# A change to a kernel

A Trainium2 kernel in Tile for eight cores. Each change is traced through the code before it is run; then its result is given, and at the end why.

## The inputs

The reference program's inputs, by name, type and shape, before any split over the cores:

~~~text
x: bfloat16 [64, 32, 256]
ctx_512: bfloat16 [64, 257, 128]
L0_xattn_Wq: bfloat16 [256, 1024]
L0_xattn_Wk: bfloat16 [128, 1024]
L0_xattn_Wv: bfloat16 [128, 1024]
L0_xattn_Wo: bfloat16 [1024, 256]
L0_xattn_bo: bfloat16 [256]
L0_attn_Wq: bfloat16 [256, 256]
L0_attn_bq: bfloat16 [256]
L0_attn_Wk: bfloat16 [256, 256]
L0_attn_bk: bfloat16 [256]
L0_attn_Wv: bfloat16 [256, 256]
L0_attn_bv: bfloat16 [256]
L0_attn_Wo: bfloat16 [256, 256]
L0_attn_bo: bfloat16 [256]
L0_attn_nrope_freq: bfloat16 [1]
L0_ffn_Wr: bfloat16 [8, 256]
L0_ffn_br: bfloat16 [8]
L0_ffn_Wl1: bfloat16 [8, 256, 1024]
L0_ffn_bl1: bfloat16 [8, 1024]
L0_ffn_Wl2: bfloat16 [8, 512, 256]
L0_ffn_bl2: bfloat16 [8, 256]
L0_ffn_biases_N: bfloat16 [8]
~~~

## The kernel

This version passes the check below.

~~~python
import math
import concourse.bass as bass
from concourse import mybir
F32 = mybir.dt.float32
BF16 = mybir.dt.bfloat16
U32 = mybir.dt.uint32
I32 = mybir.dt.int32
AF = mybir.ActivationFunctionType
OP = mybir.AluOpType
AX = mybir.AxisListType
NB = 8
NQ = 32
NK = 257
KT = [(0, 86), (86, 86), (172, 85)]
H = 16
NE = 8
def input_shard_spec():
    s8 = ("core_a", "core_b", "hbm")
    return {"x": (s8, None, None), "ctx_512": (s8, None, None)}
def kernel(tc, ins, outs):
    nc = tc.nc
    x_d, ctx_d = ins["x"], ins["ctx_512"]
    out_d = outs[0]
    P = 128
    import contextlib
    with contextlib.ExitStack() as es:
        wp = es.enter_context(tc.tile_pool(name="wp", bufs=1))
        wk = es.enter_context(tc.tile_pool(name="wk", bufs=2))
        ps = es.enter_context(tc.tile_pool(name="ps", bufs=1, space=bass.MemoryType.PSUM))
        def psS(shape, dt=F32, name="psS"):
            return ps.tile(shape, dt, tag="S", bufs=3, name=name)
        def psT(shape, dt=F32, name="psT"):
            return ps.tile(shape, dt, tag="T", bufs=2, name=name)
        def psO(shape, dt=F32, name="psO"):
            return ps.tile(shape, dt, tag="O", bufs=1, name=name)
        def psM(shape, dt=F32, name="psM", c=0):
            return ps.tile(shape, dt, tag=f"M{c}", bufs=1, name=name)
        frq = wp.tile([P, 1], BF16, name="frq")
        x_sb = wp.tile([P, 2, 256], BF16, name="x_sb")
        wk_sb = wp.tile([P, 1024], BF16, name="wk_sb")
        wq_sb = wp.tile([P, 2, 1024], BF16, name="wq_sb")
        ctx_sb = wp.tile([P, NB, 3, 128], BF16, name="ctx_sb")
        wv_sb = wp.tile([P, 1024], BF16, name="wv_sb")
        wo_sb = wp.tile([P, 8, 256], BF16, name="wo_sb")
        w2_sb = wp.tile([P, 2, 768], BF16, name="w2_sb")
        wo2_sb = wp.tile([P, 2, 256], BF16, name="wo2_sb")
        def load_ctx(eng, kt, hf):
            k0, kn = KT[kt]
            eng.dma_start(out=ctx_sb[:kn, 4 * hf:4 * hf + 4, kt, :], in_=ctx_d[4 * hf:4 * hf + 4, k0:k0 + kn, :].rearrange("b p c -> p b c"))
        brow = wp.tile([1, 256 + 768 + 256], BF16, name="brow")
        rrow = wp.tile([1, 2, 2 * NE], BF16, name="rrow")
        nc.vector.memset(rrow[:], 0.0)
        wr_sb = wp.tile([NE, 256], BF16, name="wr_sb")
        bl1_sb = wp.tile([64, 128], BF16, name="bl1_sb")
        bl2_sb = wp.tile([NE, 256], BF16, name="bl2_sb")
        nc.sync.dma_start(out=x_sb[:], in_=x_d[:, :, :].rearrange("b q d -> (b q) d").rearrange("(h p) d -> p h d", p=P))
        nc.scalar.dma_start(out=frq[:], in_=ins["L0_attn_nrope_freq"][:].unsqueeze(0).to_broadcast([P, 1]))
        nc.sync.dma_start(out=wq_sb[:], in_=ins["L0_xattn_Wq"].rearrange("(k p) n -> p k n", p=P))
        nc.scalar.dma_start(out=wk_sb[:], in_=ins["L0_xattn_Wk"][:, :])
        for kt in range(3):
            load_ctx(nc.sync, kt, 0)
        for kt in range(3):
            load_ctx(nc.sync, kt, 1)
        nc.sync.dma_start(out=wv_sb[:], in_=ins["L0_xattn_Wv"][:, :])
        nc.sync.dma_start(out=wo_sb[:], in_=ins["L0_xattn_Wo"].rearrange("(k p) n -> p k n", p=P))
        nc.sync.dma_start(out=brow[:, 0:256], in_=ins["L0_xattn_bo"][:].unsqueeze(0))
        for i, n in enumerate(["Wq", "Wk", "Wv"]):
            nc.sync.dma_start(out=w2_sb[:, :, i * 256:(i + 1) * 256], in_=ins["L0_attn_" + n].rearrange("(k p) n -> p k n", p=P))
        for off, n in [(256, "L0_attn_bq"), (512, "L0_attn_bk"), (768, "L0_attn_bv"), (1024, "L0_attn_bo")]:
            nc.sync.dma_start(out=brow[:, off:off + 256], in_=ins[n][:].unsqueeze(0))
        nc.sync.dma_start(out=wo2_sb[:], in_=ins["L0_attn_Wo"].rearrange("(k p) n -> p k n", p=P))
        nc.sync.dma_start(out=wr_sb[:], in_=ins["L0_ffn_Wr"][:, :])
        nc.sync.dma_start(out=bl1_sb[:], in_=ins["L0_ffn_bl1"].rearrange("e (k p) -> (e k) p", p=P))
        nc.sync.dma_start(out=rrow[:, 1, NE:2 * NE], in_=ins["L0_ffn_biases_N"][:].unsqueeze(0))
        for a in range(2):
            nc.sync.dma_start(out=rrow[:, 0, a * NE:(a + 1) * NE], in_=ins["L0_ffn_br"][:].unsqueeze(0))
        nc.sync.dma_start(out=bl2_sb[:], in_=ins["L0_ffn_bl2"][:, :])
        wl1_sb, wl2_sb = [], []
        for e in range(NE):
            a = wp.tile([P, 2, 1024], BF16, name=f"wl1_{e}")
            nc.sync.dma_start(out=a[:], in_=ins["L0_ffn_Wl1"][e].rearrange("(k p) n -> p k n", p=P))
            wl1_sb.append(a)
            b = wp.tile([P, 4, 256], BF16, name=f"wl2_{e}")
            nc.sync.dma_start(out=b[:], in_=ins["L0_ffn_Wl2"][e].rearrange("(k p) n -> p k n", p=P))
            wl2_sb.append(b)
        nc.scalar.preload_act_table_set("silu_and_others")
        def make_ident(t, n):
            nc.gpsimd.memset(t, 0.0)
            nc.gpsimd.affine_select(out=t, in_=t, compare_op=OP.not_equal, fill=1.0, base=0, pattern=[[-1, n]], channel_multiplier=1)
        warm = wp.tile([P, 512], BF16, name="warm")
        nc.vector.memset(warm[:], 0.0)
        idb = wp.tile([P, P], BF16, name="idb")
        make_ident(idb[:], P)
        mhalf = wp.tile([P, 2], F32, name="mhalf")
        nc.gpsimd.memset(mhalf[:], -0.5)
        iota_p = wp.tile([P, 1], I32, name="iota_p")
        nc.gpsimd.iota(iota_p[:], pattern=[[0, 1]], base=0, channel_multiplier=1)
        io8i = wp.tile([P, 16], I32, name="io8i")
        nc.gpsimd.iota(io8i[:], pattern=[[1, 16]], base=0, channel_multiplier=0)
        ones_r = wp.tile([1, P], BF16, name="ones_r")
        nc.gpsimd.memset(ones_r[:], 1.0)
        idf = wp.tile([P, P], F32, name="idf")
        make_ident(idf[:], P)
        Pts = []
        for i in range(3):
            t = wp.tile([P, 4, NK + 1], BF16, name=f"Pt{i}")
            nc.gpsimd.memset(t[:, :, NK:NK + 1], 0.0)
            Pts.append(t)
        def layernorm(src, out_ap, tagp):
            st = wk.tile([P, 6], F32, tag=tagp + "st", name="st")
            nc.vector.bn_stats(out=st[:], in_=src)
            mv = wk.tile([P, 2], F32, tag=tagp + "mv", name="mv")
            nc.vector.bn_aggr(out=mv[:], in_=st[:])
            ve = wk.tile([P, 1], F32, tag=tagp + "ve", name="ve")
            nc.vector.tensor_scalar(out=ve[:], in0=mv[:, 1:2], scalar1=1e-5, scalar2=None, op0=OP.add)
            rs = wk.tile([P, 1], F32, tag=tagp + "rs", name="rs")
            nc.gpsimd.tensor_tensor(out=rs[:], in0=ve[:], in1=mhalf[:, 0:1], op=OP.pow)
            yield
            nc.vector.tensor_scalar(out=out_ap, in0=src, scalar1=mv[:, 0:1], scalar2=rs[:, 0:1], op0=OP.subtract, op1=OP.mult)
        def mm(out, lhsT, rhs, start=True, stop=True):
            nc.tensor.matmul(out, lhsT, rhs, start=start, stop=stop)
        ENG = mybir.EngineType
        xn1T = wp.tile([P, 2, 2, P], BF16, name="xn1T")
        wkT = wp.tile([P, 8, P], BF16, name="wkT")
        ctxT = wp.tile([P, NB, NK + 1], BF16, name="ctxT")
        qT = wp.tile([P, 2, 8, P], BF16, name="qT")
        QT = wp.tile([P, NB, H, NQ], BF16, name="QT")
        mv1 = wp.tile([P, 2, 2], F32, name="mv1")
        ve1 = wp.tile([P, 2], F32, name="ve1")
        rs1 = wp.tile([P, 2], F32, name="rs1")
        pos_i = wp.tile([P, 1], I32, name="pos_i")
        posf = wp.tile([P, 1], F32, name="posf")
        io16 = wp.tile([P, 16], F32, name="io16")
        nexp = wp.tile([P, 16], F32, name="nexp")
        base_t = wp.tile([P, 1], F32, name="base_t")
        base_b = wp.tile([P, 16], F32, name="base_b")
        ang = wp.tile([P, 16], F32, name="ang")
        acs = wp.tile([P, 16], F32, name="acs")
        sn = wp.tile([P, 16], F32, name="sn")
        cs = wp.tile([P, 16], F32, name="cs")
        ropeC = wp.tile([P, 2, 16], F32, name="ropeC")
        ropeS = wp.tile([P, 2, 16], F32, name="ropeS")
        mask4f = wp.tile([P, 4], F32, name="mask4f")
        mask4 = wp.tile([P, 4, NQ], BF16, name="mask4")
        def ctx_tr(b):
            pt = psT([P, 3, 86], BF16, name="ctxps")
            for kt, (k0, kn) in enumerate(KT):
                nc.tensor.transpose(pt[:, kt, :kn], ctx_sb[:kn, b, kt, :], idb[:kn, :kn])
            nc.vector.tensor_copy(out=ctxT[:, b, 0:NK], in_=pt[:].rearrange("p a b -> p (a b)")[:, 0:NK])
        def xn_tr(hf):
            xn = wk.tile([P, 256], BF16, tag="xn1", name="xn1")
            nc.vector.tensor_scalar(out=xn[:], in0=x_sb[:, hf, :], scalar1=mv1[:, hf, 0:1], scalar2=rs1[:, hf:hf + 1], op0=OP.subtract, op1=OP.mult)
            pt = psM([P, 2, P], BF16, name="xn1ps")
            for k in range(2):
                nc.tensor.transpose(pt[:, k, :], xn[:, k * P:(k + 1) * P], idb[:])
            nc.vector.tensor_copy(out=xn1T[:, :, hf, :], in_=pt[:])
        def q_proj(hf, g):
            pq = psS([P, 4, P], name="pq")
            for i in range(4):
                for k in range(2):
                    mm(pq[:, i, :], wq_sb[:, k, (4 * g + i) * P:(4 * g + i + 1) * P], xn1T[:, k, hf, :], k == 0, k == 1)
            (nc.scalar.copy if g == 0 else nc.vector.tensor_copy)(out=qT[:, hf, 4 * g:4 * g + 4, :], in_=pq[:])
        def qk_proj(hf, g, par):
            pq = psS([P, 4, P], name="pq2")
            for i in range(4):
                mm(pq[:, i, :], wkT[par * 64:(par + 1) * 64, 4 * g + i, :], qT[par * 64:(par + 1) * 64, hf, 4 * g + i, :])
            dst = QT[:, 4 * hf:4 * hf + 4].rearrange("p b (k two) q -> p two k b q", two=2)[:, par, 4 * g:4 * g + 4]
            src = pq[:].rearrange("p i (b q) -> p i b q", q=NQ)
            if par == 0 and (g, hf) != (0, 0):
                nc.scalar.mul(out=dst, in_=src, mul=0.125)
            else:
                nc.vector.tensor_scalar(out=dst, in0=src, scalar1=0.125, scalar2=None, op0=OP.mult)
        def startup():
            wps = psM([P, 512], name="wps")
            for i in range(8):
                mm(wps[:], warm[:, 0:P], warm[:])
            for hf in range(2):
                st = wk.tile([P, 6], F32, tag="st1", name="st1")
                nc.vector.bn_stats(out=st[:], in_=x_sb[:, hf, :])
                nc.vector.bn_aggr(out=mv1[:, hf, :], in_=st[:])
            nc.vector.tensor_scalar(out=ve1[:], in0=mv1[:, :, 1], scalar1=1e-5, scalar2=None, op0=OP.add)
            nc.gpsimd.tensor_tensor(out=rs1[:], in0=ve1[:], in1=mhalf[:], op=OP.pow)
            nc.scalar.activation(out=base_t[:], in_=frq[:], func=AF.Tanh, scale=0.5)
            nc.vector.tensor_copy(out=io16[:], in_=io8i[:])
            nc.vector.tensor_scalar(out=nexp[:], in0=io16[:], scalar1=-1.0 / 16.0, scalar2=None, op0=OP.mult)
            nc.vector.tensor_scalar(out=base_b[:], in0=base_t[:].to_broadcast([P, 16]), scalar1=1700.0, scalar2=10000.0, op0=OP.mult, op1=OP.add)
            nc.gpsimd.tensor_tensor(out=ang[:], in0=base_b[:], in1=nexp[:], op=OP.pow)
            nc.vector.tensor_scalar(out=pos_i[:], in0=iota_p[:], scalar1=31, scalar2=None, op0=OP.bitwise_and)
            nc.vector.tensor_scalar(out=posf[:], in0=pos_i[:], scalar1=2.0 * math.pi / 31.0, scalar2=None, op0=OP.mult)
            xn_tr(0)
            pt = psT([P, 8, P], BF16, name="wkps")
            for k in range(8):
                nc.tensor.transpose(pt[:, k, :], wk_sb[:, k * P:(k + 1) * P], idb[:])
            q_proj(0, 0)
            nc.vector.tensor_copy(out=wkT[:], in_=pt[:])
            nc.vector.tensor_scalar(out=ang[:], in0=ang[:], scalar1=posf[:, 0:1], scalar2=-math.pi, op0=OP.mult, op1=OP.add)
            PI_ = 3.1415925
            nc.vector.tensor_scalar(out=ang[:], in0=ang[:], scalar1=PI_, scalar2=-PI_, op0=OP.min, op1=OP.max)
            nc.vector.tensor_scalar(out=acs[:], in0=ang[:], scalar1=-1.0, scalar2=None, op0=OP.mult)
            nc.vector.tensor_tensor(out=acs[:], in0=acs[:], in1=ang[:], op=OP.min)
            nc.vector.tensor_scalar(out=acs[:], in0=acs[:], scalar1=math.pi / 2, scalar2=None, op0=OP.add)
            nc.scalar.activation(out=sn[:], in_=ang[:], func=AF.Sin)
            nc.scalar.activation(out=cs[:], in_=acs[:], func=AF.Sin)
            nc.scalar.preload_act_table_set("exp_and_others")
            q_proj(0, 1)
            qk_proj(0, 0, 0)
            qk_proj(0, 0, 1)
            ctx_tr(0)
            qk_proj(0, 1, 0)
            qk_proj(0, 1, 1)
            ctx_tr(1)
        def late_consts():
            for i in range(2):
                nc.vector.tensor_scalar(out=ropeC[:, i, :], in0=cs[:], scalar1=-1.0, scalar2=None, op0=OP.mult)
            nc.vector.tensor_copy(out=ropeS[:, 0, :], in_=sn[:])
            nc.vector.tensor_scalar(out=ropeS[:, 1, :], in0=sn[:], scalar1=-1.0, scalar2=None, op0=OP.mult)
            nc.vector.tensor_reduce(out=mask4f[:], in_=idf[:].rearrange("p (b k) -> p b k", k=32), axis=AX.X, op=OP.add)
            nc.gpsimd.tensor_copy(out=mask4[:], in_=mask4f[:].unsqueeze(2).to_broadcast([P, 4, NQ]))
        x3all = wp.tile([P, 2, 8, 256], BF16, name="x3all")
        wrT = wp.tile([P, 2, 2, NE], BF16, name="wrT")
        bl1T = wp.tile([P, 64], F32, name="bl1T")
        def prep_router():
            pt = psM([P, 2, NE], BF16, name="wrps")
            for k in range(2):
                nc.tensor.transpose(pt[:, k, :], wr_sb[:, k * P:(k + 1) * P], idb[:NE, :NE])
            nc.vector.tensor_copy(out=wrT[:], in_=pt[:].unsqueeze(2).to_broadcast([P, 2, 2, NE]))
            pt = psM([P, 64], BF16, name="blps")
            nc.tensor.transpose(pt[:], bl1_sb[:], idb[:64, :64])
            nc.vector.tensor_copy(out=bl1T[:], in_=pt[:])
        ao = [wp.tile([P, 8, P], BF16, name=f"ao{hf}") for hf in range(2)]
        st = {}
        last_exp, pe_exp = [None], [None]
        def stB(b, t):
            hf, bb = divmod(b, 4)
            Pt = Pts[b % 3]
            if t == 0:
                st[b] = (wk.tile([P, 4], F32, tag="nm", bufs=3, name="nm"), wk.tile([P, 4], F32, tag="sm", bufs=3, name="sm"), wk.tile([P, 4], F32, tag="rc", bufs=3, name="rc"))
            nm, sm, rc = st[b]
            s = psS([P, NK], name="s")
            mm(s[:], QT[:, b, 4 * t:4 * t + 4, :].rearrange("p h q -> p (h q)"), ctxT[:, b, 0:NK])
            nc.vector.tensor_reduce(out=nm[:, t:t + 1], in_=s[:], axis=AX.X, op=OP.max, negate=True)
            last_exp[0] = nc.scalar.activation(out=Pt[:, t, 0:NK], in_=s[:], func=AF.Exp, bias=nm[:, t:t + 1], accum_out=sm[:, t:t + 1])
        def stN(b, u, eng=None):
            Pt = Pts[b % 3]
            nm, sm, rc = st[b]
            t = 2 * u
            nc.vector.reciprocal(out=rc[:, t:t + 2], in_=sm[:, t:t + 2])
            if eng is None:
                nc.gpsimd.tensor_tensor(out=Pt[:, t:t + 2, 0:NK], in0=Pt[:, t:t + 2, 0:NK], in1=rc[:, t:t + 2].unsqueeze(2).to_broadcast([P, 2, NK]), op=OP.mult)
            else:
                for w in range(t, t + 2):
                    nc.vector.tensor_scalar(out=Pt[:, w, 0:NK], in0=Pt[:, w, 0:NK], scalar1=rc[:, w:w + 1], scalar2=None, op0=OP.mult)
        def stC(b, u):
            Pt = Pts[b % 3]
            if u == 0:
                st[b, "PT"] = wk.tile([P, 3, 512], BF16, tag="PT", bufs=2, name="PT")
            pt = psT([86, 3, 256], BF16, name="ptps")
            for t in range(2):
                for kt in range(3):
                    nc.tensor.transpose(pt[:, kt, t * P:(t + 1) * P], Pt[:, 2 * u + t, kt * 86:(kt + 1) * 86], idb[:])
            nc.vector.tensor_copy(out=st[b, "PT"][:86, :, u * 256:(u + 1) * 256], in_=pt[:])
        def stO(b):
            PT = st[b, "PT"]
            o = psO([P, H, NQ], name="o")
            for kt, (k0, kn) in enumerate(KT):
                mm(o[:].rearrange("p h q -> p (h q)"), ctx_sb[:kn, b, kt, :], PT[:kn, kt, :], kt == 0, kt == 2)
            OT = wk.tile([P, H, NQ], BF16, tag="OT", bufs=2, name="OT")
            nc.scalar.copy(out=OT[:], in_=o[:])
            st[b, "OT"] = OT
        def stD(b):
            hf, bb = divmod(b, 4)
            OT = st[b, "OT"]
            pv = psO([P, 8, NQ], name="pv")
            for par in range(2):
                for i in range(8):
                    h = 2 * i + par
                    mm(pv[par * 64:(par + 1) * 64, i, :], wv_sb[:, h * 64:(h + 1) * 64], OT[:, h, :])
            nc.scalar.copy(out=ao[hf][:, :, bb * NQ:(bb + 1) * NQ], in_=pv[:])
        def xattn_gen():
            for i in range(10):
                c = i - 1
                d = i - 2
                if i < 8:
                    stB(i, 0)
                if 0 <= c < 8:
                    stN(c, 1, 1 if c == 7 else None)
                if i < 8:
                    stB(i, 1)
                yield
                if d >= 0:
                    stO(d)
                    yield
                if i < 8:
                    stB(i, 2)
                if 0 <= c < 8:
                    stC(c, 0)
                    yield
                if i < 8:
                    stB(i, 3)
                    stN(i, 0)
                yield
                if d >= 0:
                    stD(d)
                    if d == 3:
                        yield "D3"
                if 0 <= c < 8:
                    stC(c, 1)
                if i + 2 < 8:
                    ctx_tr(i + 2)
                yield
            yield "D7"
        def xproj(hf):
            px = psM([P, 256], name="px", c=hf)
            mm(px[:], ones_r[:], brow[:, 0:256], True, False)
            for k in range(8):
                mm(px[:], ao[hf][:, k, :], wo_sb[:, k, :], False, k == 7)
            x1 = wk.tile([P, 256], F32, tag="x1", name="x1")
            nc.vector.tensor_tensor(out=x1[:], in0=px[:], in1=x_sb[:, hf, :], op=OP.add)
            return x1
        def selfattn(hf, x1):
            xn = wk.tile([P, 256], BF16, tag="xn2", name="xn2")
            yield from layernorm(x1[:], xn[:], "l2")
            yield
            pt = psM([P, 2, P], BF16, name="xn2ps", c=hf)
            for k in range(2):
                nc.tensor.transpose(pt[:, k, :], xn[:, k * P:(k + 1) * P], idb[:])
            xT = wk.tile([P, 2, P], BF16, tag="xn2T", name="xn2T")
            nc.scalar.copy(out=xT[:], in_=pt[:])
            yield
            pqk = psM([P, 8, 64], name="pqk", c=hf)
            pqkf = pqk[:].rearrange("p h d -> p (h d)")
            mm(pqkf, ones_r[:], brow[:, 256:768], True, False)
            for k in range(2):
                mm(pqkf, xT[:, k, :], w2_sb[:, k, 0:512], False, k == 1)
            pv = psM([P, 256], name="pv2", c=hf)
            mm(pv[:], ones_r[:], brow[:, 768:1024], True, False)
            for k in range(2):
                mm(pv[:], xT[:, k, :], w2_sb[:, k, 512:768], False, k == 1)
            v = wk.tile([P, 256], BF16, tag="v", name="v")
            nc.scalar.copy(out=v[:], in_=pv[:])
            qk = wk.tile([P, 8, 64], BF16, tag="qk", name="qk")
            nc.scalar.copy(out=qk[:, :, 0:32], in_=pqk[:, :, 0:32])
            t1 = wk.tile([P, 8, 2, 16], F32, tag="t1", name="t1")
            t2 = wk.tile([P, 8, 2, 16], F32, tag="t2", name="t2")
            sp = pqk[:, :, 32:64].rearrange("p h (t j) -> p h t j", t=2)
            nc.vector.tensor_tensor(out=t1[:], in0=sp, in1=ropeC[:].unsqueeze(1).to_broadcast([P, 8, 2, 16]), op=OP.mult)
            nc.vector.tensor_tensor(out=t2[:], in0=sp[:, :, ::-1, :], in1=ropeS[:].unsqueeze(1).to_broadcast([P, 8, 2, 16]), op=OP.mult)
            nc.vector.tensor_tensor(out=qk[:, :, 32:64].rearrange("p h (t j) -> p h t j", t=2), in0=t1[:], in1=t2[:], op=OP.add)
            yield
            pt = psM([64, 8, P], BF16, name="qkps", c=hf)
            for h in range(8):
                nc.tensor.transpose(pt[:, h, :], qk[:, h, :], idb[:])
            qkT = wk.tile([64, 8, P], BF16, tag="qkT", name="qkT")
            nc.vector.tensor_copy(out=qkT[:, 0:5], in_=pt[:, 0:5])
            nc.scalar.copy(out=qkT[:, 5:8], in_=pt[:, 5:8])
            yield
            sc = psM([P, 4, NQ], name="sc", c=hf)
            for b in range(4):
                for h in range(4):
                    mm(sc[b * 32:(b + 1) * 32, h, :], qkT[:, h, b * 32:(b + 1) * 32], qkT[:, 4 + h, b * 32:(b + 1) * 32])
            mx = wk.tile([P, 4], F32, tag="mx", name="mx")
            nc.vector.tensor_reduce(out=mx[:], in_=sc[:], axis=AX.X, op=OP.max)
            sd = wk.tile([P, 4, NQ], F32, tag="sd", name="sd")
            nc.vector.tensor_tensor(out=sd[:], in0=sc[:], in1=mx[:].unsqueeze(2).to_broadcast([P, 4, NQ]), op=OP.subtract)
            yield
            pe = wk.tile([P, 4, NQ], F32, tag="pe", name="pe")
            if hf == 0:
                pe_exp[0] = nc.scalar.activation(out=pe[:], in_=sd[:], func=AF.Exp, scale=0.125)
            else:
                tt = wk.tile([P, 4, NQ], F32, tag="tt", name="tt")
                nc.scalar.activation(out=tt[:], in_=sd[:], func=AF.Tanh, scale=0.0625)
                dn = wk.tile([P, 4, NQ], F32, tag="dn", name="dn")
                nc.vector.tensor_scalar(out=dn[:], in0=tt[:], scalar1=-1.0, scalar2=1.0, op0=OP.mult, op1=OP.add)
                nc.vector.reciprocal(out=dn[:], in_=dn[:])
                nc.vector.scalar_tensor_tensor(out=pe[:], in0=tt[:], scalar=1.0, in1=dn[:], op0=OP.add, op1=OP.mult)
            yield
            sm = wk.tile([P, 4], F32, tag="sm2", name="sm2")
            nc.vector.tensor_reduce(out=sm[:], in_=pe[:], axis=AX.X, op=OP.add)
            nc.vector.reciprocal(out=sm[:], in_=sm[:])
            at = wk.tile([P, 4, NQ], BF16, tag="at", name="at")
            nc.vector.tensor_tensor(out=at[:], in0=pe[:], in1=sm[:].unsqueeze(2).to_broadcast([P, 4, NQ]), op=OP.mult)
            aT = wk.tile([P, 4, NQ], BF16, tag="aT", name="aT")
            nc.vector.transpose(out=aT[:].rearrange("p h q -> p (h q)"), in_=at[:].rearrange("p h q -> p (h q)"))
            bd = wk.tile([P, 4, 4, NQ], BF16, tag="bd", name="bd")
            nc.vector.tensor_tensor(out=bd[:], in0=aT[:].unsqueeze(2).to_broadcast([P, 4, 4, NQ]), in1=mask4[:].unsqueeze(1).to_broadcast([P, 4, 4, NQ]), op=OP.mult)
            yield
            po = psM([P, 2, P], name="po", c=hf)
            for h in range(4):
                mm(po[(h % 2) * 64:(h % 2) * 64 + 64, h // 2, :], v[:, h * 64:(h + 1) * 64], bd[:, h].rearrange("p b q -> p (b q)"))
            ao = wk.tile([P, 2, P], BF16, tag="ao2", name="ao2")
            nc.scalar.copy(out=ao[:], in_=po[:])
            yield
            px = psM([P, 256], name="px2", c=hf)
            mm(px[:], ones_r[:], brow[:, 1024:1280], True, False)
            for k in range(2):
                mm(px[:], ao[:, k, :], wo2_sb[:, k, :], False, k == 1)
            x2 = wk.tile([P, 256], F32, tag="x2", name="x2")
            nc.vector.tensor_tensor(out=x2[:], in0=px[:], in1=x1[:], op=OP.add)
            return x2
        def router(hf, x2):
            xn = wk.tile([P, 256], F32, tag="xn3", name="xn3")
            yield from layernorm(x2[:], xn[:], "l3")
            yield
            pt = psM([P, 2, P], F32, name="xn3ps", c=hf)
            for k in range(2):
                nc.tensor.transpose(pt[:, k, :], xn[:, k * P:(k + 1) * P], idf[:])
            xTb = wk.tile([P, 2, P], BF16, tag="xn3Tb", name="xn3Tb")
            nc.scalar.copy(out=xTb[:], in_=pt[:])
            xTl = wk.tile([P, 2, P], BF16, tag="xn3Tl", name="xn3Tl")
            nc.vector.tensor_tensor(out=xTl[:], in0=pt[:], in1=xTb[:], op=OP.subtract)
            yield
            pr = psM([P, 2, NE], F32, name="prt", c=hf)
            prf = pr[:].rearrange("p a e -> p (a e)")
            mm(prf, ones_r[:], rrow[:, 0], True, False)
            mm(prf, ones_r[:], rrow[:, 1], False, False)
            for k in range(2):
                mm(prf, xTb[:, k, :], wrT[:, k].rearrange("p a e -> p (a e)"), False, False)
            for k in range(2):
                mm(prf, xTl[:, k, :], wrT[:, k].rearrange("p a e -> p (a e)"), False, k == 1)
            yield
            t8 = wk.tile([P, 8], F32, tag="t8", name="t8")
            nc.vector.max(out=t8[:], in_=pr[:, 1])
            i8 = wk.tile([P, 8], U32, tag="i8", name="i8")
            nc.vector.max_index(out=i8[:], in_max=t8[:], in_values=pr[:, 1])
            if8 = wk.tile([P, 8], F32, tag="if8", name="if8")
            nc.vector.tensor_copy(out=if8[:], in_=i8[:])
            m2 = wk.tile([P, NE], F32, tag="m2", name="m2")
            nc.vector.tensor_scalar(out=m2[:], in0=io16[:, 0:8], scalar1=if8[:, 1:2], scalar2=None, op0=OP.is_equal)
            df = wk.tile([P, NE], F32, tag="df", name="df")
            nc.vector.scalar_tensor_tensor(out=df[:], in0=io16[:, 0:8], scalar=if8[:, 0:1], in1=m2[:], op0=OP.is_equal, op1=OP.subtract)
            dsx = wk.tile([P, NE], F32, tag="dsx", name="dsx")
            ds = wk.tile([P, 1], F32, tag="ds", name="ds")
            nc.vector.scalar_tensor_tensor(out=dsx[:], in0=df[:], scalar=1.0, in1=pr[:, 0], op0=OP.mult, op1=OP.mult, accum_out=ds[:])
            yield
            th = wk.tile([P, 1], F32, tag="th", name="th")
            nc.scalar.activation(out=th[:], in_=ds[:], func=AF.Tanh, scale=0.5)
            yield
            sm = wk.tile([P, NE], F32, tag="sm3", name="sm3")
            nc.vector.scalar_tensor_tensor(out=sm[:], in0=m2[:], scalar=2.0, in1=df[:], op0=OP.mult, op1=OP.add)
            ew = wk.tile([P, NE], BF16, tag="ew", name="ew")
            nc.vector.scalar_tensor_tensor(out=ew[:], in0=df[:], scalar=th[:, 0:1], in1=sm[:], op0=OP.mult, op1=OP.add)
            yield
            G = wk.tile([P, NE, P], BF16, tag="G", name="G")
            for g in range(2):
                pg = psM([P, 4, P], name="pg", c=hf)
                for i in range(4):
                    mm(pg[:, i, :], ew[:, 4 * g + i:4 * g + i + 1].to_broadcast([P, P]), idb[:])
                nc.scalar.mul(out=G[:, 4 * g:4 * g + 4, :], in_=pg[:], mul=0.5)
            yield
            pw = psM([NE, P], BF16, name="pw", c=hf)
            nc.tensor.transpose(pw[:], ew[:], idb[:])
            ewT = wk.tile([NE, P], BF16, tag="ewT", name="ewT")
            nc.vector.tensor_scalar(out=ewT[:], in0=pw[:], scalar1=0.5, scalar2=None, op0=OP.mult)
            return xTb, G, ewT, x2
        def expert_gen(hf, xTb, G, ewT, x2):
            y = (psO if hf == 0 else psM)([P, 256], name="y")
            mm(y[:], ewT[:], bl2_sb[:], True, False)
            pend = []
            def ymm(e, u):
                for k in range(4):
                    mm(y[:], u[:, k, :], wl2_sb[e][:, k, :], False, e == NE - 1 and k == 3)
            for e in range(NE):
                pa = psS([P, 4, P], name="pa")
                sa = wk.tile([P, 4, P], BF16, tag="sa", bufs=3, name="sa")
                sg = wk.tile([P, 4, P], BF16, tag="sg", bufs=3, name="sg")
                u = wk.tile([P, 4, P], BF16, tag="u", bufs=3, name="u")
                pe_bias = False
                nsp = 2 if hf == 0 else 0
                def up(p, off):
                    if pe_bias:
                        c = e * 8 + off
                        mm(p[:].rearrange("p a b -> p (a b)"), bl1_sb[:], idb[:64, c:c + 4].unsqueeze(2).to_broadcast([64, 4, P]), True, False)
                    for i in range(4):
                        for k in range(2):
                            mm(p[:, i, :], wl1_sb[e][:, k, (off + i) * P:(off + i + 1) * P], xTb[:, k, :], k == 0 and not pe_bias, k == 1 and (i == 3 or not pe_bias))
                up(pa, 0)
                if pe_bias:
                    nc.scalar.activation(out=sa[:], in_=pa[:], func=AF.Silu)
                else:
                    for i in range(4):
                        nc.scalar.activation(out=sa[:, i, :], in_=pa[:, i, :], func=AF.Silu, bias=bl1T[:, e * 8 + i:e * 8 + i + 1])
                if hf == 1 and e == NE - 1:
                    nc.vector.tensor_tensor(out=sg[:], in0=sa[:], in1=G[:, e, :].unsqueeze(1).to_broadcast([P, 4, P]), op=OP.mult)
                else:
                    for g in range(2):
                        nc.gpsimd.tensor_tensor(out=sg[:, 2 * g:2 * g + 2], in0=sa[:, 2 * g:2 * g + 2], in1=G[:, e, :].unsqueeze(1).to_broadcast([P, 2, P]), op=OP.mult)
                yield
                pb = psT([P, 4, P], name="pb1")
                up(pb, 4)
                yield
                if len(pend) > 1:
                    ymm(*pend.pop(0))
                if pe_bias:
                    nc.vector.tensor_tensor(out=u[:], in0=pb[:], in1=sg[:], op=OP.mult)
                else:
                    if nsp:
                        bs = wk.tile([P, 2, P], BF16, tag="bs", bufs=3, name="bs")
                        for i in range(nsp):
                            nc.scalar.activation(out=bs[:, i, :], in_=pb[:, i, :], func=AF.Identity, bias=bl1T[:, e * 8 + 4 + i:e * 8 + 5 + i])
                        nc.vector.tensor_tensor(out=u[:, 0:nsp, :], in0=bs[:], in1=sg[:, 0:nsp, :], op=OP.mult)
                    for i in range(nsp, 4):
                        nc.vector.scalar_tensor_tensor(out=u[:, i, :], in0=pb[:, i, :], scalar=bl1T[:, e * 8 + 4 + i:e * 8 + 5 + i], in1=sg[:, i, :], op0=OP.add, op1=OP.mult)
                pend.append((e, u))
                yield
            while pend:
                ymm(*pend.pop(0))
            nc.vector.tensor_tensor(out=x3[hf][:], in0=y[:], in1=x2[:], op=OP.add)
            yield
        x3 = [wp.tile([P, 256], BF16, name=f"x3_{hf}") for hf in range(2)]
        def gather(hf):
            with tc.collective(replica_groups=[list(range(8))], shared_outs=[x3all[:, hf]], sems=1) as cc:
                (recv,) = cc.sems
                cc.remote_dma_broadcast_einops(x3all[:, hf], x3[hf][:], remote_sem=recv, repeat="R p f -> S p R f")
                cc.wait_inc(recv, 16, acquire=[x3all[:, hf]])
            ov = out_d[:, :, :].rearrange("b q d -> (b q) d").rearrange("(r h p) d -> h p r d", h=2, p=P)
            nc.sync.dma_start(out=ov[hf], in_=x3all[:, hf])
        res = {}
        def chain_gen(hf):
            x1 = xproj(hf)
            yield
            x2 = yield from selfattn(hf, x1)
            yield
            res[hf] = yield from router(hf, x2)
        def prep_gen():
            xn_tr(1)
            yield
            for g in range(2):
                q_proj(1, g)
                yield
            for g in range(2):
                for par in range(2):
                    qk_proj(1, g, par)
                    yield
            late_consts()
            yield
            prep_router()
        def merge(main, sides, ratio, until=None):
            cnt = 0
            for tag in main:
                cnt += 1
                if tag is not None:
                    if tag == until:
                        return
                if cnt % ratio == 0 and sides:
                    if next(sides[0], "end") == "end":
                        sides.pop(0)
        def drain(sides):
            while sides:
                for g in list(sides):
                    if next(g, "end") == "end":
                        sides.remove(g)
        with tc.manual_schedule(engines={ENG.PE, ENG.DVE, ENG.Activation, ENG.Pool}):
            startup()
        if True:
            xg = xattn_gen()
            next(xg)
            next(xg)
            sides = [prep_gen()]
            merge(xg, sides, 1, "D3")
            sides.append(chain_gen(0))
            drain(sides)
            sides = []
            merge(xg, sides, 1, "D7")
            c1 = chain_gen(1)
            while 0 not in res:
                pass
            with tc.issue_after(pe_exp[0].ins), tc.issue_after(last_exp[0].ins):
                nc.scalar.preload_act_table_set("silu_and_others")
            drain([c1])
            wp2 = psS([P, 512], name="wp2")
            for i in range(26):
                mm(wp2[:, 0:256].rearrange("p (a b) -> p a b", a=8), warm[:, 0:P], ao[1][:, :, 64:96])
            merge(expert_gen(0, *res[0]), [], 2)
            merge(expert_gen(1, *res[1]), [], 2)
        gather(0)
        gather(1)
~~~

## The check

Each version is built for the chip and then run in the instruction-level simulator with its race detector on. The run must end, and the outputs must be finite and agree with the reference within bounds. A version can fail by a data race, a semaphore race, a deadlock, NaN or inf, wrong values, a read of memory that it has not written, or a refusal by the build. The simulator fills memory that was never written with NaN and refuses most reads of bytes that still belong to an earlier tile. Tile gives a tile its slot at its first write; tiles of one tag take their slots in the order in which the code first writes them, while other ready work may be reordered; a deadlock over slots is found when the kernel is built.

## Change 1, to the kernel above

~~~diff
--- before.py
+++ after.py
@@ -298,6 +298,8 @@
                 if i < 8:
                     stB(i, 3)
                     stN(i, 0)
+                    if i == 3:
+                        yield "B3"
                 yield
                 if d >= 0:
                     stD(d)
@@ -556,7 +558,9 @@
             next(xg)
             next(xg)
             sides = [prep_gen()]
+            merge(xg, [], 1, "B3")
             merge(xg, sides, 1, "D3")
+            drain(sides)
             sides.append(chain_gen(0))
             drain(sides)
             sides = []
~~~

### Trace

1. Hunk 1: in `xattn_gen`, an extra `yield "B3"` after `stB(3, 3)` and `stN(3, 0)`. It adds no instruction, only a pause point. Hunk 2: a new `merge(xg, [], 1, "B3")` ahead of `merge(xg, sides, 1, "D3")`, and a `drain(sides)` after it, before `sides.append(chain_gen(0))`. Together they move where `prep_gen` is emitted. Touched: `xn1T`, `qT`, `QT` for batches 4 to 7, `ropeC`, `ropeS`, `mask4`, `wrT`, `bl1T`, and PSUM tags M0 and S.

2. Does the generator survive the early return? `merge` returns inside `for tag in main` while `xg` is still held by the outer code, so the generator is only paused. The existing "D3" return uses the same mechanism. The next `merge` resumes right after `yield "B3"`, at the plain `yield`. That question closes on the held name `xg`.

3. Side steps that `prep_gen` needs: 1 `xn_tr(1)`; 2 and 3 `q_proj(1, 0)`, `q_proj(1, 1)`; 4 to 7 `qk_proj(1, g, par)` in order (0,0), (0,1), (1,0), (1,1); 8 `late_consts`; 9 `prep_router`, which ends it.

4. Schedule before the change. Two `next(xg)` calls use the first two yields of trip 0. The third yield, at the end of trip 0, gives side step 1. Trip 1 (`d = -1`) has four yields, giving steps 2 to 5. Trip 2 (`d = 0`) has five, giving steps 6 to 9 and the exhausted generator. All four `qk_proj(1, ...)` calls are thus emitted before trip 4.

5. Schedule after the change. `merge(xg, [], 1, "B3")` has an empty side list, so the rest of trip 0, trips 1 and 2, and trip 3 up to `stN(3, 0)` emit no side step. These trips read `QT[:, b]` for b = 0 to 3, written in `startup()` by `qk_proj(0, ...)`, whose destination is `QT[:, 4 * hf:4 * hf + 4]` with hf = 0. That part is written in time.

6. From "B3" on. The plain `yield` gives step 1, `xn_tr(1)`. Then come `stD(1)`, `stC(2, 1)`, `ctx_tr(5)` and the closing yield of trip 3, giving step 2, `q_proj(1, 0)`. Trip 4 starts with `stB(4, 0)`.

7. Who has written `QT[:, 4]` by then? `stB(4, 0)` issues `mm(s[:], QT[:, b, 4 * t:4 * t + 4, :]..., ctxT[:, b, 0:NK])` with b = 4, heads 0 to 3. The only writers of batches 4 to 7 are `qk_proj(1, g, par)`, steps 4 to 7, and none has been emitted. `QT` has one tile with no memset. Its first write, in `startup()`, gives it a slot but covers batches 0 to 3 only.

8. Could dependency tracking hold the matmul back until the later write? Tile derives dependencies from accesses already traced. A write traced after the read becomes a write-after-read edge: `qk_proj(1, 0, 0)` waits for the `stB(4, 0)` matmul. Reordering cannot turn that round, so the read meets unwritten bytes on every schedule.

9. The rest of trip 4: `stB(4, 1)` runs before its first yield, also too early (heads 4 to 7). That yield gives step 3; the yield after `stO(2)` gives step 4, heads 0, 2, 4, 6. `stB(4, 2)` reads heads 8 to 11, which belong to g = 1, still unwritten. Step 5 follows `stC(3, 0)`, and `stB(4, 3)` reads heads 12 to 15, unwritten as well. Steps 6 and 7 close trip 4, so `stB(5, 0)` finds `QT[:, 5]` written. Batch 4 alone is affected, in full.

10. The other operand, `ctxT[:, 4]`, comes from `ctx_tr(4)` in trip 2, so it is present. Steps 8 and 9 fall in trip 5, before `stD(3)` and "D3"; `late_consts` and `prep_router` therefore precede `chain_gen(0)`. The new `drain(sides)` finds nothing left to emit. No slot cycle appears: S tiles are still first written in code order, and each of those in `xattn_gen` and `prep_gen` has its reader directly behind it.

11. Weighing: one fault, certain on every schedule. The matmul of `stB(4, 0)` reads `QT[:, 4, 0:4, :]`, never written and holding the NaN fill. NaN would spread through `nm`, the Exp and into the output, but the first event is the read itself. The forecast is a read of unwritten memory, with NaN as the neighbouring description.

Verdict before the run: it reads memory that it has not written, or goes out of bounds (chance of passing: 3 in 100).

### Result

The version read memory that it had not written, or went out of bounds.

~~~text
concourse.bass_interp.WorkerFailure: Worker process crashed during simulation: 1 (exit code 1), 2 (exit code 1), 3 (exit code 1), 4 (exit code 1), 5 (exit code 1), 6 (exit code 1), 7 (exit code 1), 8 (exit code 1)
Worker 1 raised RuntimeError: Attempt to read data for sbuf tensor QT_208 (id: 50) accessed memory that's uninitialized
(The other workers' errors are in this exception's `raised`, and on stderr.)
~~~

## Trying a fix

Step 7 found it: QT_208 in the message is `QT`, read uninitialized; likely at batch 4 in `stB(4, 0)`, since the message prints no index. The repair must emit seven side steps first; pausing in trip 2 supplies exactly seven and keeps the late start.

~~~diff
--- before.py
+++ after.py
@@ -299,5 +299,5 @@
                     stB(i, 3)
                     stN(i, 0)
-                    if i == 3:
+                    if i == 2:
                         yield "B3"
                 yield
~~~

The pause leaves two yields in trip 2 and five in trip 3: seven side steps, so `qk_proj(1, 1, 1)` precedes `stB(4, 0)`. Batches 4 to 7 are then complete before any read. The margin is zero steps, which is the main counting risk. Steps 8 and 9 fall in trip 4, ahead of "D3". S and M0 tiles interleave differently, but each has a reader directly behind it, so a slot deadlock is unlikely. Chance of passing: 94 in 100.

The patched version passed the check.

The run confirms that an earlier pause closes the read; the patched version was not run on a chip. The patch cures the fault, and gives up one trip of the delay. "The repair must emit seven side steps first" is false: `stB(4, 0)` and `stB(4, 1)` need five, and trip 4 supplies the other two before `stB(4, 2)`. So "The margin is zero steps" is false too: it is two. By that count, a pause right after `stB(3, 1)` would also do.

## Why change 1 failed

The deciding rule comes from Tile's access tracking: a write traced after a read becomes a write-after-read edge, so it cannot supply that read. Before the change, side steps started at the end of trip 0 and all four `qk_proj(1, g, par)` calls were emitted in trips 1 and 2.

A chip would be harmed too by the code's order: batch 4 scores would use whatever bytes SBUF held (not run).

The trace in hindsight. The forecast was right. Step 7 decided it, and step 8 closed the reordering escape; both hold. Recounted: trip 0 has three yields, trip 1 four, trip 2 five, and `prep_gen` ends on its ninth call, in trip 2 before the change, in trip 5 after it and in trip 4 in the patched version. The result settles that the read itself is met before NaN reaches an output; the message does not name the reading matmul.

To carry over. When a change moves where an interleaved generator is advanced, count its yields against the consumer's trips and check that each read of a slice of a shared tile is still traced after the writes that supply it.
